# A change to a kernel

A Trainium2 kernel in raw Bass. Each change is traced through the code before it is run; then its result is given, and at the end why.

## The inputs

From the reference program:

~~~python
kernel_name = 'mk_gnn_resnorm_d1_gnn_r16_bf87d7'
_drawn_inputs = setup_inputs
def setup_inputs(seed: int=0):
    np.random.seed(seed)
    _w = jnp.asarray
    def _rec_inputs():
        import jax
        import jax.numpy as jnp
        _gk = jax.random.key(seed)
        x = 0.0002542 + 0.9999 * jax.random.normal(jax.random.fold_in(_gk, 1), (6250, 128), jnp.float32)
        src = jax.random.randint(jax.random.fold_in(_gk, 2), (100000,), 0, 6250, jnp.int32)
        dst = jnp.minimum((6250 * jax.random.uniform(jax.random.fold_in(_gk, 3), (100000,)) ** 2.0).astype(jnp.int32), 99999)
        _o = jnp.argsort(dst, stable=True)
        src = src[_o]
        dst = dst[_o]
        edge_type_4 = jax.random.randint(jax.random.fold_in(_gk, 12), (100000,), 0, 4, jnp.int32)
        return (x, src, dst, edge_type_4)
    x, src, dst, edge_type_4 = _rec_inputs()
    def _L0_gnn_setup():
        import jax, jax.numpy as jnp
        import numpy as np
        N_NODES = 6250
        N_EDGES = 40000
        D = 128
        N_REL = 4
        N_LAYERS = 3
        def _rgcn_conv(x, edge_index, edge_type, W, root, bias):
            src, dst = (edge_index[0], edge_index[1])
            x_src = x[src]
            out = x @ root + bias
            for r in range(N_REL):
                mask = (edge_type == r).astype(x.dtype)
                s = jax.ops.segment_sum(x_src * mask[:, None], dst, num_segments=N_NODES)
                c = jax.ops.segment_sum(mask, dst, num_segments=N_NODES)
                mean = s / jnp.maximum(c, 1.0)[:, None]
                out = out + mean @ W[r]
            return out
        key = jax.random.key(seed)
        k = jax.random.split(key, 6)
        edge_index = jax.random.randint(k[0], (2, N_EDGES), 0, N_NODES, dtype=jnp.int32)
        edge_type = jax.random.randint(k[1], (N_EDGES,), 0, N_REL, dtype=jnp.int32)
        x_init = jax.random.normal(k[2], (N_NODES, D), dtype=jnp.float32)
        scale = 1.0 / np.sqrt(D)
        weights = jax.random.normal(k[3], (N_LAYERS, N_REL, D, D), dtype=jnp.float32) * scale
        roots = jax.random.normal(k[4], (N_LAYERS, D, D), dtype=jnp.float32) * scale
        biases = jax.random.normal(k[5], (N_LAYERS, D), dtype=jnp.float32) * 0.01
        return {'edge_index': edge_index, 'edge_type': edge_type, 'x_init': x_init, 'weights': weights, 'roots': roots, 'biases': biases}
    _L0_gnn_all = _L0_gnn_setup()
    _L0_gnn_in = {k: v for k, v in _L0_gnn_all.items() if k in ('weights', 'roots', 'biases')}
    del _L0_gnn_all
    return {'x': x, 'src': src, 'dst': dst, 'edge_type_4': edge_type_4, 'L0_gnn_weights': _L0_gnn_in['weights'], 'L0_gnn_roots': _L0_gnn_in['roots'], 'L0_gnn_biases': _L0_gnn_in['biases']}
def setup_inputs(seed=0):
    import zlib
    import numpy as np
    out = dict(_drawn_inputs(seed))
    spreads = {}
    factors = {'L0_gnn_biases': 7.639}
    for name, (base, spread) in spreads.items():
        noise = np.random.default_rng([zlib.crc32(name.encode()), seed]).standard_normal(out[name].shape)
        drawn = base * np.exp(spread * noise) if base else spread * noise
        out[name] = jnp.asarray(drawn.astype(out[name].dtype))
    for name, factor in factors.items():
        out[name] = (out[name] * factor).astype(out[name].dtype)
    return out
~~~

## The kernel

This version passes the check below. Parts that the changes do not touch are left out, as marked.

~~~python
import itertools
import math
import numpy as np
import concourse.bass as bass
import concourse.mybir as mybir
from contextlib import ExitStack
F32 = mybir.dt.float32
I32 = mybir.dt.int32
U8 = mybir.dt.uint8
BF16 = mybir.dt.bfloat16
F16 = mybir.dt.float16
F32R = mybir.dt.float32r
ALU = mybir.AluOpType
ACT = mybir.ActivationFunctionType
AX = mybir.AxisListType
P = 128
D = 128
NR = 4
NL = 3
# ... lines 20 to 26 stand in the diff
STRAIGHT = 3
BANK = 4
REACH = 50, 68, 86, 128
STRIDES = 107, 122, 128
LAG, ENDING, BEHIND, SPREAD, TURN, EASE, ROWS = 12.0, 100.0, 20.0, 10.0, 6.0, 4.0, 1.5
CH, PIECE, TAHEAD, LATER = 4, 2, 4, 2
GATHER = 1.36, 1.25
LAST = 10
class Plan:
    def __init__(self, N, E):
        self.N, self.E = N, E
        self.NP = NP = -(-E // RW)
        self.NG = NG = -(-E // 512)
        self.NT = -(-E // P)
        self.NB = NB = -(-N // P)
        node = lambda g: N * (g / NG) ** 2
        self.need = [max(0, int((node(g) - 96) // P)) for g in range(2 * NP)]
        self.win = []
        g = 0
        while len(self.win) < max(WINDOWS):
            h, w = g, len(self.win)
            while h + 1 < NG // 2 and node(h + 1) - node(g) <= SPAN and (w < DENSE or h < g + FOUR):
                h += 1
            if h == g:
                break
            m = (h - g) * 512 * (P if w < DENSE else BUCKET) / N
            c = math.ceil((m + 4.8 * math.sqrt(m)) / P)
            if w >= DENSE and c > 1:
                break
            self.win.append((g, h, c))
            g = h
        self.stride = []
        for a, b, _ in self.win:
            m = node(b) - node(a)
            self.stride.append(min(c for c in STRIDES if c == P or m * (1 + 4.3 / math.sqrt(512 * (b - a))) + 1 <= c))
        self.strides = sorted(set(self.stride))
        self.TH = 4 * g
        self.D = min(DENSE, len(self.win))
        self.NK = -(-N // BUCKET)
        self.parts = [NB if w < self.D else self.NK for w in range(len(self.win))]
        self.slot0, n = [], 0
        self.at, m = [], 0
        for (_, _, c), k in zip(self.win, self.parts):
            self.slot0.append(n)
            self.at.append(m)
            n += c * k
            m += k
        self.NSL, self.WB = n, m
        self.quads = [list(range(a, min(a + 4, self.NK))) for a in range(0, self.NK, 4)]
        self.duos = [list(range(a, min(a + 2, self.NK))) for a in range(0, self.NK, 2)]
        self.W = [min(w, len(self.win)) for w in WINDOWS]
        self.G1 = [self.win[w - 1][1] for w in self.W]
        self.sparse = [list(range(a, NG)) for a in self.G1]
        self.straight = range(self.W[0], self.W[0] + STRAIGHT)
        assert self.straight.stop <= len(self.win)
        self.sparse[0] = list(range(self.win[self.straight.stop - 1][1], NG))
        g = self.sparse[0][0]
        span = [node(h + 1) - node(h) for h in range(2 * NP)]
        self.reach = [min(c for c in REACH if c == P or s * (1 + 5.5 / math.sqrt(512)) + 2 <= c) for s in span]
        self.reach[:g] = [P] * g
        self.reaches = sorted(set(self.reach[g:NG]))
        assert P not in self.reaches
        self.KH = []
        self.most = np.full(2 * NP, 2.0 * FAR, np.float32)
        for w, g in zip(self.W, self.G1):
            last = self.win[w - 1][0]
            k = min(NB, max(int(node(last) + 40) // P + 2, int(node(g) + 40) // P + 1))
            self.most[last] = min(self.most[last], P * (k - 1))
            if g < NG:
                self.most[g] = min(self.most[g], P * k - 1)
            self.KH.append(k)
        self.chunks = [list(range(a, min(a + CH, NB))) for a in range(0, NB, CH)]
        self.pieces = [list(range(a, min(a + PIECE, NB))) for a in range(0, NB, PIECE)]
        self.phases, cur = [], []
        for w, (a, b, _) in enumerate(self.win):
            n = (b - self.win[cur[0]][0]) * 4 if cur else 0
            if cur and (w == self.D or n * self.parts[w] > 110 * NB or len(cur) * self.parts[w] > 256 - self.parts[w]):
                self.phases.append(cur)
                cur = []
            cur.append(w)
        self.phases.append(cur)
        self.binned = [range(self.W[li - 1] if li else 0, self.W[li]) for li in range(NL)]
        self.built = [range(min(b.start, self.D), min(b.stop, self.D)) for b in self.binned]
        self.second = [[(w not in self.binned[li]) and (self.binned[li].start - w) % 2 == 0 for w in range(self.W[li])]
                       for li in range(NL)]
# ... lines 112 to 118 stand in the diff
def constants(N, E):
    pl = Plan(N, E)
    e = np.arange(P, dtype=np.float32)
    return {
        "c_ident": np.eye(P, dtype=np.float32),
        "c_iota": np.tile(e, (P, 1)),
        "c_tri": np.stack([(e[None, :] < e[:, None]), (e[:, None] < e[None, :])], 1).astype(np.float32),
        "c_col": np.stack([N + e, NR * N + e, e, e + P, -e, -(e + P), np.ones(P)], 1).astype(np.float32),
        "c_need": (P * np.array(pl.need, np.float32)).reshape(pl.NP, 2),
        "c_most": np.concatenate([pl.most.reshape(pl.NP, 2), np.array(pl.reach, np.float32).reshape(pl.NP, 2) - 1], 1),
        "c_odd": np.tile(np.concatenate([odd_rows(c, np.float32) for c in pl.reaches]), (P, 1)),
        "c_odd16": np.tile(np.concatenate([odd_rows(NR * c, np.float16) for c in pl.strides]), (P, 1)),
        "c_irep": np.tile(np.repeat(np.arange(max([P] + [c * pl.NB for _, _, c in pl.win]), dtype=np.float16), 4), (P, 1)),
    }
def schedule(pl, R, first, spare):
    land = 2.5
    NPC = len(pl.pieces)
    NX = -(-pl.NB // 4)
    layers = []
    def cost(li, it):
        if it[0] == "X":
            return 0.0, 0.7, 0.7
        if it[0] == "P":
            c, k = pl.win[it[1]][2], pl.parts[it[1]]
            return 4 * (0.12 + c * 0.04), 1.1 + 4 * (0.07 + c * k / 960), 0.8 + 0.2 * c
        if it[0] == "C":
            c, m = pl.win[it[1]][2], len(pl.pieces[it[2]])
            if it[1] in pl.built[li]:
                return m * (0.44 + 0.22 * c), 0.44 * m * c, 1.0 * m
            return m * 0.44, 0.0, 0.4 * m
        if it[0] == "T":
            return 0.3, 0.0, 0.0
        if it[0] in "BD":
            m, half = len(pl.duos[it[2]]), pl.shared[li]
            return (0.23 if it[0] == "B" else 0.46) * m, (0.45 if half else 0.36) * m, (0.3 if half else 0.44) * m
        return {"N": (0.0, 2.0, 0.0), "M": (0.0, 0.0, 0.0), "F": (0.0, 0.7, 0.0), "G": (0.9, 0.6, 0.0)}[it[0]]
    for li in range(NL):
        W, KH, sparse = pl.W[li], pl.KH[li], pl.sparse[li]
        NS = len(sparse)
        ntile = [min(4, pl.NT - 4 * g) for g in sparse]
        gather = GATHER[li > 0]
        start = START_PE if li == 0 else 0.0
        pe = dve = act = start
        pool = START_POOL if li == 0 else 0.0
        arrive, eaten, items = [], [], []
        dense = []
        bins = lambda w: [("P", w, g) for g in range(pl.win[w][0], pl.win[w][1])]
        xs = [("X", li, b) for b in range(NX)]
        if 0 in pl.binned[li]:
            for n, it in enumerate(bins(0)):
                dense.append(it)
# ... lines 170 to 177 stand in the diff
            for k in range(NPC):
                if li and w == 0 and k % 2 == 0:
                    dense.append(("X", li, k // 2))
                dense.append(("C", w, k))
                if k == 6 and w:
                    dense.append(("G", w - 1))
                while nxt and (many - len(nxt)) * (NPC - 6) < many * (k + 1):
                    dense.append(nxt.pop(0))
                if k == NPC - 4:
                    dense.append(("M", w))
                    if w + 1 in pl.binned[li]:
                        dense.append(("N", w + 1))
                if k == NPC - 2 and w + 1 == pl.D and w + 1 < W:
                    dense.append(("T", w + 1, 0))
            dense.append(("F", w))
        ND = len(pl.duos)
        for w in range(pl.D, W):
            nxt = bins(w + 1) if w + 1 in pl.binned[li] else []
            many = len(nxt)
            for k in range(ND):
                if k % 2 == 0 and k // 2 + 1 < len(pl.quads):
                    dense.append(("T", w, k // 2 + 1))
                elif k == ND - 1 and w + 1 < W:
                    dense.append(("T", w + 1, 0))
                dense.append(("B", w, k))
                if k:
                    dense.append(("D", w, k - 1))
                if k == 3:
                    dense.append(("G", w - 1))
                while nxt and (many - len(nxt)) * (ND - 4) < many * (k + 1):
                    dense.append(nxt.pop(0))
                if k == ND - 3:
                    dense.append(("M", w))
                    if w + 1 in pl.binned[li]:
                        dense.append(("N", w + 1))
            dense += [("D", w, ND - 1), ("F", w)]
        dense.append(("G", W - 1))
        pace = max(1.0, (pool + sum(ntile) * gather - start - ENDING) / sum(max(cost(li, it)) for it in dense))
        due = start
        done, late = KH, list(range(KH))
        after = [min([c for c in range(1, W) if pl.need[pl.win[c][0]] > k], default=W) for k in late]
        ready, row_at = [], 0.0
        batch, batches, added = [], [], [0, 0]
        log = [(-1e9, 0)]
        if li == 0:
            items.append(("A", tuple(("Z", w) for w in pl.straight)))
        def summed(it):
            nonlocal batch
            if not batch and len(batches) > 1:
                flush()
            items.append(it)
            batch.append((it, pe))
            if len(batch) >= (BANK if NS - len(eaten) > LAST else 2):
                batches.append(batch)
                batch = []
        def flush():
            b = batches.pop(0)
            items.append(("A", tuple(it for it, _ in b)))
            for it, _ in b:
                added[it[0] == "G"] += 1
            log.append((pe, added[0]))
        def settled():
            m = 0
            while m < len(late) and (added[1] >= after[late[m]] if after[late[m]] < W else added[1] == W and full >= KH):
                m += 1
            return m
        def step_pool():
            nonlocal pool
            n = len(arrive)
            if n >= NS:
                return False
            before = n - R
            if li == 0:
                before = -1 if n < first else n - R
            if before >= len(eaten):
                return False
            pool = max(pool, eaten[before] if before >= 0 else 0.0) + ntile[n] * gather
            arrive.append(pool + land)
            return True
        while True:
# ... lines 258 to 324 left out
            elif nx and (free or nx[0] != "G") and (nx[0] != "C" or li or n >= min(spare, NS)) and (n == NS or (nx[0] == "X" and not li) or due <= pe):
# ... lines 326 to 330 left out
                if nx[0] == "F" and nx[1] + 1 < min(W, pl.D) and not pl.second[li][nx[1]] and not pl.second[li][nx[1] + 1]:
# ... lines 332 to 336 left out
            elif n < NS or dense:
# ... lines 338 to 342 left out
                elif not step_pool():
                    assert nx
# ... lines 345 to 353 left out
def rgcn_kernel(nc, x, src, dst, typ, weights, roots, biases, c_ident, c_iota, c_tri, c_col, c_need,
                c_most, c_odd, c_odd16, c_irep, out):
    N, E = x.shape[0], src.shape[0]
    pl = Plan(N, E)
# ... lines 358 to 360 left out
    NK = NR * N
# ... lines 362 to 375 left out
    W = len(pl.win)
    NCH, NPC = len(pl.chunks), len(pl.pieces)
# ... lines 378 to 381 left out
    wbase = [sum(pl.W[:li]) for li in range(NL)]
# ... lines 383 to 387 left out
    assert set(pl.stride[:pl.D]) == {pl.stride[0]}
    DN, NKB, NQD, ND = pl.D, pl.NK, len(pl.quads), len(pl.duos)
    CUT = 4 * pl.win[DN - 1][1]
# ... lines 391 to 410 left out
    for li, items in enumerate(layers):
        for n, it in enumerate(items):
# ... lines 413 to 420 left out
            elif it[0] == "C" and it[1] in pl.built[li]:
# ... lines 422 to 451 left out
    for li, items in enumerate(layers):
# ... lines 453 to 455 left out
    piece_no, chunk_no = {}, {}
    for li, items in enumerate(layers):
        for it in items:
            if it[0] == "C":
                piece_no[li, it] = len(piece_no)
                chunk_no.setdefault((li, it[1], it[2] // 2), len(chunk_no))
    cbase = [sum(1 for l, _ in piece_no if l < li) for li in range(NL)]
# ... lines 463 to 465 left out
    f_no = {(li, ("F", w)): wbase[li] + w for li in range(NL) for w in range(pl.W[li])}
    pairs, first_of, of_block, last_of = [], {}, {}, {}
    for li, it in ((li, it) for li, items in enumerate(layers) for it in items):
        if it[0] == "C" and it[1] in pl.built[li]:
            _, w, k = it
            first_of[it] = len(pairs)
            for i in pl.pieces[k]:
                of_block[w, i] = len(pairs)
                pairs += [(w, i, j) for j in range(pl.win[w][2])]
            first_of[it, "end"] = last_of[w] = len(pairs)
    batch_of, batches = {}, []
    for v, (w, _, _) in enumerate(pairs):
        if not batches or len(batches[-1]) == 4 or pairs[batches[-1][0]][0] != w:
            batches.append([])
        batch_of[v] = (len(batches) - 1, len(batches[-1]))
        batches[-1].append(v)
    ctx = ExitStack()
    with ctx:
        sb = lambda name, shape, dt=F32: ctx.enter_context(nc.sbuf_tensor(name, shape, dt))
        ps = lambda name, shape: ctx.enter_context(nc.psum_tensor(name, shape, F32))
        sem = lambda name: ctx.enter_context(nc.semaphore(name))
        ctx.enter_context(nc.allow_non_contiguous_dma("the biases and the rows' edges, one element a partition"))
        Y = [nc.dram_tensor(f"ytab{i}", [NK, D], F32).ap() for i in range(2)]
        h_dram = [x] + [nc.dram_tensor(f"hrows{li}", [N, D], F32).ap() for li in range(1, NL)]
        acc_dram = nc.dram_tensor("acc_dram", [(NB + 1) * P, D], F32).ap()
        NC = -(-(NK + P) // P)
        cnt_dram = nc.dram_tensor("cnt_dram", [NC * P, 1], F32).ap()
        w_dram = [nc.dram_tensor(f"w_dram{w}", [NR, pl.stride[w]], F32).ap() for w in range(W)]
        small_counts = [w > 0 and pl.win[w][2] <= 2 for w in range(DN)]
        a_dram = [nc.dram_tensor(f"a_dram{w}", [P, NB * KD], U8 if small_counts[w] else F16).ap() for w in range(DN)]
        kept = [g for g in range(NG) if g >= min(pl.G1[1:])]
        s_dram = {g: nc.dram_tensor(f"s_dram{g}", [P, 4 * (pl.reach[g] + 1)], F32).ap() for g in kept}
        stores, loads = {}, {}
        for n, (li, g) in enumerate(sgroups):
            if li == 0 and g in s_dram:
                stores[n] = 16 * (1 + sum(m % NS == n % NS for m in stores))
            if li:
                loads[n] = 16 * (1 + sum(m % NS == n % NS for m in loads))
        ident, iota = sb("ident", [P, P]), sb("iota", [P, P])
        dumpc = sb("dumpc", [P, 7])
        ident16 = sb("ident16", [P, P], F16)
        rows3 = lambda z, n: z.rearrange("p (a c) -> p a c", a=3)[:, :, 0:(n + 1) // 3]
        run3 = lambda z: z.rearrange("p (a c) -> p a c", a=3)
        odd_f, odd_h = sb("odd_f", [P, sum(c + 4 for c in pl.reaches)]), sb("odd_h", [P, sum(NR * c + 4 for c in pl.strides)], F16)
        key_at = [sum(NR * c + 4 for c in pl.strides[:j]) for j in range(len(pl.strides))]
        keys_of = {c: rows3(odd_h[:, o:o + NR * c + 4], NR * c) for o, c in zip(key_at, pl.strides)}
        odd_at = [sum(c + 4 for c in pl.reaches[:j]) for j in range(len(pl.reaches))]
        odd_of = {c: rows3(odd_f[:, o:o + c + 4], c) for o, c in zip(odd_at, pl.reaches)}
        irep = sb("irep", [P, 4 * max([P] + width)], F16)
        need_t, most_t = sb("need_t", [NP, 2]), sb("most_t", [NP, 4])
        ends = sb("ends", [NP, 2, 2, 2])
        cin = sb("cin", [NP, 2, 2])
        chk = sb("chk", [NP, 8])
        viol = sb("viol", [P, 4])
        basew = sb("basew", [P, W + 1])
        starts = [g for g, _, _ in pl.win] + [pl.win[-1][1]]
        cfirst = sb("cfirst", [NP, 2, NR])
        cfi = sb("cfi", [NP, 3, 2, 2], I32)
        cf4 = sb("cf4", [NR, 2, NP])
        delta, most_w, over_by = sb("delta", [P, W]), sb("most_w", [P, W]), sb("over_by", [P, W])
        flag_i = sb("flag_i", [1, 1], I32)
        flagf = sb("flagf", [1, 2])
        brow = sb("brow", [1, 2, NP], I32)
        idxc = sb("idxc", [P, NT4], I32)
        relc, wc = sb("relc", [P, NT4]), sb("wc", [P, NT4])
        val0, val1 = sb("val0", [P, TH], F16), sb("val1", [P, TH])
        colc = sb("colc", [P, TH], F16)
        place = sb("place", [P, 2, TH], F16)
        B = sb("node", [P, NW])
        wt = sb("wt", [P, NL, NR, D])
        rt = sb("rt", [P, NL, D])
        bt = sb("bt", [P, NL])
        ring = sb("ring", [P, R * 512])
        slot_size = [4 * P if b in XS else 4 * (max(pl.reaches) + 1) for b in range(NS)]
        slot_at = [sum(slot_size[:b]) for b in range(NS + 1)]
        S = sb("S", [P, slot_at[NS]])
        flat = lambda a, b: S[:, slot_at[a]:slot_at[b]]
        tri = flat(2, 5)[:, NT4:NT4 + 2 * P].rearrange("p (a c) -> p a c", a=2)
        lower, upper = tri[:, 0, :], tri[:, 1, :]
# ... lines 545 to 556 stand in the diff
        recr, reck = sb("recr", [P, NSL], F16), sb("reck", [P, NSL])
        WB = pl.WB
        OH = max(NO * (KD + 2) // 2 + NQ * 2 * P, 2 * 2 * 4 * P)
        PBW = 8 * P + 12 * max(width)
        vsize = max(NR * P + OH + NPB * PBW // 2, 4 * WB + 4 * TH + 4 * (NP + 2) + TH // 2)
        with nc.sbuf_tensor("V", [P, vsize], F32) as V:
            pass
        sb("V_products", [P, NR * P])
        oT = sb("oT", [P, 2, 2, 4 * P], F32R)
        sb("V_rest", [P, vsize - NR * P - 2 * 2 * 4 * P])
        cap, tot, offs, adj = (V[:, i * WB:(i + 1) * WB] for i in range(4))
        blk, tmpi, tmp2 = (V[:, 4 * WB + i * TH:4 * WB + (i + 1) * TH].bitcast(I32) for i in range(3))
        relw = V[:, 4 * WB + 3 * TH:4 * WB + 4 * TH]
        rowt = V[0:2, 4 * WB + 4 * TH:4 * WB + 4 * TH + 4 * (NP + 2)].rearrange("r (a b c) -> r a b c", a=2, b=2)
        blk16 = V[:, 4 * WB + 4 * TH + 4 * (NP + 2):4 * WB + 4 * TH + 4 * (NP + 2) + TH // 2].bitcast(F16)
        ms = V[:, 0:NR * P]
        vfree = 4 * WB + 4 * TH + 4 * (NP + 2) + TH // 2
        in_v = (NR * P + OH + NPB * PBW // 2 - vfree) // P
        in_s = 4 * len(XS)
        in_w = in_s + in_v
        ohk = V[:, NR * P:NR * P + NO * (KD + 2) // 2].bitcast(F16).rearrange("p (v c) -> p v c", v=NO)[:, :, 0:KD + 1]
        ohs = V[:, NR * P + OH - NQ * 2 * P:NR * P + OH].bitcast(F16).rearrange("p (b c i) -> p b c i", b=NQ, i=4)
        by4 = lambda z: z.rearrange("p (c i) -> p c i", i=4)
        pb = V[:, NR * P + OH:NR * P + OH + NPB * PBW // 2].bitcast(F16).rearrange("p (v c) -> p v c", v=NPB)
        pbp = lambda v: by4(pb[:, v, 0:4 * P])
        pbn = lambda v: by4(pb[:, v, 4 * P:8 * P])
        pbc = lambda v, n: by4(pb[:, v, 8 * P:8 * P + 8 * n])
        pbe = lambda v, n: by4(pb[:, v, 8 * P + 8 * max(width):8 * P + 8 * max(width) + 4 * n])
        st = sb("st", [P, 4, 6])
        mv = sb("mv", [P, 4, 2])
        sd = sb("sd", [P, 4])
        rs = sb("rs", [P, 4])
        relmax = st[0:NP, 0, 0:2]
        epst = sb("epst", [P, 1])
        zx = yst[:, :, 0:NR * D].rearrange("p s (j f) -> p s j f", f=D)
        scn = pl.SCN
        RX = RW + 2
        early = 10 * RX + (scn + 1) // 2
        room = early + P + 2 * (NP + 2)
        KX = [NR * pl.stride[w] for w in pl.straight]
        tail_at, OX = room + NB * P, max(KX) + 2
        with nc.sbuf_tensor("rows", [P, tail_at + NOX * OX], F32) as U:
            pass
        okx = [U[:, tail_at + b * OX:tail_at + (b + 1) * OX] for b in range(NOX)]
        xe = [flat(s, s + 1)[:, 0:k] for s, k in zip(XS, KX)]
        xn = U[:, room:room + NB * P].rearrange("p (k f) -> p k f", f=D)
        onesf = U[:, early:early + P]
        carry = U[0:2, early + P:early + P + 2 * (NP + 2)].rearrange("r (a c) -> r a c", a=2)
        row = lambda i, dt=F32: U[0:NP, i * RX:i * RX + RW].bitcast(dt)
        a_src, a_typ, a_idx, a_dstf, a_rel = row(0, I32), row(1, I32), row(3), row(4), row(5)
        a_dstx = U[0:NP, 2 * RX:3 * RX].bitcast(I32)
        a_dst = a_dstx[:, 1:RW + 1]
        odd, upper2, own, vB, vA = row(0, I32), row(1, I32), row(7), row(8), row(9)
        T0, T1, T2 = row(3), row(4), row(5)
        mine, high, low, a_w = row(5, I32), row(8, I32), row(9, I32), row(6)
        sc = U[:, 10 * RX:10 * RX + (scn + 1) // 2].bitcast(F16)
        m16 = U[:, 6 * RX:6 * RX + (scn + 1) // 2].bitcast(F16)
        mask0 = ring[:, 0:(scn + 1) // 2].bitcast(F16)
        brep = U[:, 3 * RX:3 * RX + (scn + 1) // 2].bitcast(F16)
        rep_of = lambda i: brep[:, 0:pl.span[i] * pl.parts[pl.phases[i][0]]].rearrange("p (b t) -> p b t", t=pl.span[i])
        xs = sb("xs", [P, 2, NB, D], F32R)
        with nc.sbuf_tensor("afull", [P, AF, PIECE, KD], F32R) as afull:
            pass
        gs = sb("gs", [P, 2, 2 * 2 * D], F32R)
        okb = sb("okb", [P, 6, NR * P + 2], F32R)
        over = 2 * 4 * D + 6 * (NR * P + 2)
        if over < AF * PIECE * KD:
            sb("afull_rest", [P, AF * PIECE * KD - over])
        over = max(over, AF * PIECE * KD)
        aring = sb("aring", [P, AS, CH, KD], F16)
        def counts(w, s):
            if small_counts[w]:
                return aring[:, s].rearrange("p i c -> p (i c)").bitcast(U8)[:, 0:CH * KD].rearrange("p (i c) -> p i c", c=KD)
            return aring[:, s]
        rest = tail_at + NOX * OX - (2 * NB * P + over + AS * CH * KD // 2)
        if rest > 0:
            sb("rest", [P, rest])
        psGR, psRB = ps("psGR", [P, 512]), ps("psRB", [P, 512])
        psG, psR = psGR[:, 0:P], psRB[:, 0:P]
# ... lines 636 to 640 left out
        assert RW == 1024
# ... lines 642 to 647 left out
        def x_row(j):
# ... lines 649 to 652 left out
            if j < in_t:
                l, r = divmod(j - in_w, NR + 1)
                return wt[:, 1 + l, r, :] if r < NR else rt[:, 1 + l, :]
# ... lines 656 to 658 left out
        names = ("s_e0 s_e1 s_e2 s_k0 s_k1 s_c s_x0 s_x1 s_x2 s_b s_w0 s_w1 s_fill s_idx s_dst s_tot s_prod s_end s_car s_aw s_vio "
                 "s_tp s_tev s_fl s_small s_sm s_st s_xt s_pb s_pc s_pv s_pu "
                 "s_ym s_rm s_yev s_rev s_tA s_tV s_S s_pe s_acc s_fin s_sq s_sd s_no s_v2 s_v3 "
                 "s_mask s_copy s_rep s_bd s_oh s_dn s_fd s_fp s_wd s_mb s_xa s_cv tSP tPE tACT tDVE tPOOL gd gp s_xw s_n1 "
# ... lines 663 to 729 left out
        def sync_engine(e):
# ... lines 731 to 755 left out
            assert n2 == N_E2
# ... lines 757 to 761 left out
            e.dma_start(wt[:, 1:3].rearrange("i l r o -> i (l r) o"), weights[1:3].rearrange("l r i o -> i (l r) o")).then_inc(q["s_w1"], 16)
# ... lines 763 to 788 left out
        def sp_fast(e):
            last_piece = {cc: piece_no[li, ("C", w, min(2 * k + 1, NPC - 1))] for (li, w, k), cc in chunk_no.items()}
            def load_chunk(li, w, k):
                cc = chunk_no[li, w, k]
                if cc >= AS:
                    e.wait_ge(q["s_cv"], last_piece[cc - AS] + 1)
# ... lines 795 to 815 left out
            for li, items in enumerate(layers):
                order = [(w, k) for w in range(min(pl.W[li], DN)) if w not in pl.built[li] for k in range(NCH)]
# ... lines 818 to 856 left out
                for it in items:
# ... lines 858 to 889 left out
                    elif it[0] == "C":
# ... lines 891 to 893 left out
                        if w in pl.built[li] and piece_no[li, it] == last_piece[cc]:
                            e.wait_ge(q["s_cv"], last_piece[cc] + 1)
                            e.dma_start(a_view(w, k), counts(w, cc % AS)[:, 0:len(pl.chunks[k]), :]).then_inc(s_as[cc % AS], 16)
                        while li and order and last_piece[chunk_no[li, 0, 0] + loaded - AS] <= piece_no[li, it] + TAHEAD:
# ... lines 898 to 975 left out
        def pe_block(e, li, k):
# ... lines 977 to 986 left out
            e.matmul(y_bank(li, k)[0:bw[k], :], h, wt[:, li].rearrange("i r o -> i (r o)"),
# ... lines 988 to 1037 left out
        def tensor_engine(e):
# ... lines 1039 to 1089 left out
            assert NPH == 4
# ... lines 1091 to 1125 left out
        def pe_turned(e, v):
            e.wait_ge(q["s_xe"], v + 1)
            for r in range(NR):
                c = pl.stride[pl.straight[v]]
                last = e.matmul(psRB[:, v * P:v * P + c], wt[:, 0, r, :], xe[v][:, r * c:(r + 1) * c], start=(r == 0), stop=(r == NR - 1))
            last.then_inc(q["s_xg"], 1)
        def pe_fast(e):
# ... lines 1133 to 1136 left out
            for li, items in enumerate(layers):
                for pos, it in enumerate(items):
# ... lines 1139 to 1161 left out
                    elif it[0] == "C":
# ... lines 1163 to 1169 left out
                    elif it[0] == "G":
# ... lines 1171 to 1173 left out
                        for r in range(NR):
                            c = pl.stride[it[1]]
                            last = e.matmul(o, wt[:, li, r, :], ms[:, r * c:(r + 1) * c], start=(r == 0), stop=(r == NR - 1))
# ... lines 1177 to 1185 left out
        def pe_bins(e, w, g):
            a, b, _ = pl.win[w]
            n, v = width[w], g % NPB
            if g == a and w:
                e.wait_ge(q["s_n1"], w)
                li = [li for li in range(NL) if w in pl.binned[li]][0]
                taken = [v for v in range(pl.W[li]) if pl.second[li][v]]
# ... lines 1193 to 1204 left out
        def pe_chunk(e, li, it):
            _, w, kc = it
            cc = piece_no[li, it]
# ... lines 1208 to 1215 left out
            built = w in pl.built[li]
            bank = banks_of(li, w)
            def dense(slot, i, t_at, ends):
                m = bw[i]
                a = afull[0:m, slot, i % PIECE, :]
                if built:
# ... lines 1222 to 1226 left out
            if not built:
                e.wait_ge(q["s_cv"], cc + 1)
# ... lines 1229 to 1242 left out
            while kc == NPC - 1 and behind:
# ... lines 1244 to 1306 left out
        def scalar_engine(e):
            e.dma_start(ident[:], c_ident).then_inc(q["s_c"], 16)
            e.dma_start(xn[:, 0:nxt0, :], x[0:nxt0 * P, :].rearrange("(k p) f -> p k f", p=P)).then_inc(q["s_x0"], 16)
            e.dma_start(wt[:, 0], weights[0].rearrange("r i o -> i r o")).then_inc(q["s_w0"], 16)
# ... lines 1311 to 1356 left out
            assert fresh == [2, 3] and len(pl.phases) == 4
# ... lines 1358 to 1375 left out
        def act_fast(e):
# ... lines 1377 to 1398 left out
            for li, items in enumerate(layers):
                order = [it for it in items if it[0] == "C"]
                turned = set()
                def turn(it):
                    if it in turned or it[1] in pl.built[li]:
                        return
                    turned.add(it)
                    n, cc, m = piece_no[li, it], chunk_no[li, it[1], it[2] // 2], len(pl.pieces[it[2]])
# ... lines 1407 to 1411 left out
                    e.activation(afull[:, n % AF, 0:m, :], counts(it[1], cc % AS)[:, o:o + m, :], ACT.Copy).then_inc(q["s_cv"], 1)
# ... lines 1413 to 1423 left out
                for pos, it in enumerate(items):
                    if held and (it[0] in "ELXFPBY" or widened >= LATER or (it[0] == "C" and it[1] in pl.built[li])):
# ... lines 1426 to 1452 left out
                    elif it[0] == "F" and it[1] + 1 == DN and it[1] + 1 < pl.W[li]:
                        if not by_dve(*spread):
                            e.wait_ge(q["s_dn"], piece_no[li, ("C", it[1], NPC - 1)] + 1)
                            apart(*spread)
                        spread = None
                    elif it[0] == "C" and it[1] not in pl.built[li]:
                        n = it[1] * NPC + it[2]
# ... lines 1460 to 1462 left out
                    elif it[0] == "C" and it[1] in pl.built[li]:
                        _, w, kc = it
                        n, cc = piece_no[li, it], chunk_no[li, w, kc // 2]
# ... lines 1466 to 1478 left out
                        e.activation(counts(w, cc % AS)[:, half:half + m, :], afull[:, n % AF, 0:m, :], ACT.Copy).then_inc(q["s_cv"], 1)
# ... lines 1480 to 1495 left out
        def vector_engine(e):
# ... lines 1497 to 1573 left out
            def rank_scan(i):
# ... lines 1575 to 1580 left out
                if i == 0:
                    e.tensor_copy(basew[:], psGR[:, 400:400 + W + 1])
# ... lines 1583 to 1615 left out
            def records():
# ... lines 1617 to 1624 left out
                link(e.tensor_tensor(delta[:], basew[:, 1:W + 1], basew[:, 0:W], ALU.subtract))
# ... lines 1626 to 1628 left out
                for c, ws in itertools.groupby(range(W), lambda w: pl.stride[w]):
# ... lines 1630 to 1749 left out
        def dve_fast(e):
# ... lines 1751 to 1799 left out
            built = [0]
            def onehots(upto):
                while built[0] < min(upto, len(pairs)):
                    v = built[0]
# ... lines 1804 to 1817 left out
                    built[0] += 1
            def ahead(li, pos):
                for it in layers[li][pos:]:
                    if it[0] == "C":
                        if it[1] in pl.built[li]:
# ... lines 1823 to 1855 left out
            def take(w):
                n, o = width[w], pl.slot0[w] * 1
                e.wait_ge(q["s_pu"], pl.win[w][1])
                e.tensor_scalar(recr[:, o:o + n], psB[:, 0:n], -1.0, None, ALU.add)
                e.tensor_scalar(reck[:, o:o + n], psB[:, n:2 * n], -1.0, None, ALU.add)
                g = starts[w + 1]
                link(e.tensor_scalar(cnt[:], iota[0:NR, :], delta[0:NR, w:w + 1], cf4[:, g % 2, g // 2:g // 2 + 1],
                                     ALU.is_equal, ALU.mult))
                g = starts[w]
                link(e.tensor_tensor(cnt[:, 0:1], cnt[:, 0:1], cf4[:, g % 2, g // 2:g // 2 + 1], ALU.max))
                link(e.scalar_tensor_tensor(cnt[:], psB[0:NR, 3 * P:4 * P], 1.0, cnt[:], ALU.max, ALU.max))
                link(e.reciprocal(weights_of(w), cnt[:]))
                e.sem_inc(q["s_n1"], 1)
            def compare(li, it):
                n, m = quad_no[li, it[1], it[2]], len(pl.quads[it[2]])
                e.wait_ge(q["s_bt"], n + 1)
                slot_free(e, n)
                for b in range(2):
                    last = e.tensor_scalar(oT[:, n % 2, b, 0:m * P], tbank(t_of[li, it])[:, 0:m * P], dumpc[:, 2 + b:3 + b], None,
                                           ALU.is_equal)
                last.then_inc(q["s_ot"], 1)
            duos = [(w, k) for _, w, k in duo_no]
            def keys(n):
                w, k = duos[n]
                if n > 2:
                    e.wait_ge(q["s_bdn"], n - 2)
                for j, b in enumerate(pl.duos[k]):
                    at = pl.slot0[w] + b
                    c = pl.stride[w]
                    last = e.tensor_scalar(run3(okb[:, n % 3 * 2 + j, 0:NR * c + 1]), keys_of[c], reck[:, at:at + 1], None, ALU.is_equal)
                last.then_inc(q["s_ok"], 1)
            for n in range(SHEAD):
                build(n)
            y_stored(e, 0)
            e.wait_ge(q["s_xpe"], in_w)
            bins(0)
            lb, pending, spread = 0, None, None
            for li, items in enumerate(layers):
                for pos, it in enumerate(items):
                    if pending and it[0] != "C":
                        last_stage2(*pending)
                        pending = None
                    if it[0] == "S":
                        n = sbase[li] + it[1]
                        if n + SHEAD < sbase[1]:
                            build(n + SHEAD)
                        ahead(li, pos)
                    elif it[0] == "A":
                        add(li, it[1])
                    elif it[0] == "P":
                        if it[2] + 1 < pl.G1[-1]:
                            bins(it[2] + 1)
                        ahead(li, pos)
                    elif it[0] == "N":
                        take(it[1])
                    elif it[0] == "C" and it[1] in pl.built[li]:
                        onehots(first_of[it, "end"])
                    elif it[0] == "R":
                        k = it[1]
                        e.wait_ge(q["s_acc"], added(li, pos))
                        b = B[:, P * k:P * k + bw[k]]
                        e.tensor_scalar(b, b, 0.0, None, ALU.max).then_inc(q["s_xt"], 1)
                    elif it[0] == "X":
                        parts = x_parts(e, it)
                        e.wait_ge(q["s_xa"], x_no[it] + 1)
                        for o, s_in in parts:
                            last = e.tensor_tensor(o(1), s_in, o(0), ALU.subtract)
                        last.then_inc(q["s_xw"], 1)
                    elif it[0] == "F":
                        w = it[1]
                        f = f_no[li, it]
                        ahead(li, pos)
                        if w < DN:
                            e.wait_ge(q["s_dn"], piece_no[li, ("C", w, NPC - 1)] + 1)
                        else:
                            e.wait_ge(q["s_bdn"], duo_no[li, w, ND - 1] + 1)
                        e.wait_ge(q["s_mb"], 16 * (f + 1))
                        o = ms[:, 0:NR * pl.stride[w]]
                        e.tensor_tensor(o, banks_of(li, w)[:, 0:NR * pl.stride[w]], o, ALU.mult).then_inc(q["s_fd"], 1)
                        if w + 1 == DN and w + 1 < pl.W[li]:
# ... lines 1936 to 1941 stand in the diff
                    elif it[0] == "B":
                        _, w, k = it
                        if k + 1 < ND or w + 1 < pl.W[li]:
                            keys(duo_no[li, w, k] + 1)
                        if spread:
                            if by_dve(*spread):
                                compare(*spread)
                            spread = None
                    elif it[0] == "L":
                        last_stage(lb, it)
                        pending = (lb, it)
                        lb += 1
            if pending:
                last_stage2(*pending)
        steps = []
        def step(who, fn, dma=False):
            steps.append((who, fn, dma))
        def loop(n, body):
            outer = list(steps)
            steps.clear()
            body()
            inner = list(steps)
            steps[:] = outer
            steps.append(("loop", n, inner))
            assert inner[0][0] == "DVE"
            step("DVE", lambda e, i: e.memset(g_junk, 0.0))
        g_idx, g_sidx = (cinvr[:, 0, 8 + c:9 + c].bitcast(I32) for c in range(2))
        g_cols = cinvr[:, 0, 0:7]
        g_key, g_pri, g_mul, g_f, g_t, g_w, g_junk = (g_cols[0:1 if c == 6 else P, c:c + 1] for c in range(7))
        g_m, g_ml, g_kb = (flat(0, 1)[:, c * P:(c + 1) * P] for c in range(3))
        g_x, g_comb = (flat(1, 2)[:, c * P:(c + 1) * P] for c in range(2))
        keyc = relc
        def dve(fn):
            step("DVE", fn)
        def equal_keys(limit, dump):
            dve(lambda e, i: e.tensor_scalar(g_kb, iota[:], 0.0, g_key, ALU.mult, ALU.add))
            step("PE", lambda e, i: e.transpose(psT[1][:, 0:P], g_kb, ident[:]))
            dve(lambda e, i: e.tensor_scalar(g_m, psT[1][:, 0:P], g_key, None, ALU.is_equal))
            dve(lambda e, i: e.tensor_tensor(g_ml, g_m, lower, ALU.mult))
            dve(lambda e, i: e.tensor_reduce(g_pri, g_ml, AX.X, ALU.add))
            dve(lambda e, i: e.tensor_scalar(g_f, g_pri, 0.0, None, ALU.is_equal))
            dve(lambda e, i: e.scalar_tensor_tensor(g_f, g_key, float(limit), g_f, ALU.is_lt, ALU.mult))
            dve(lambda e, i: e.scalar_tensor_tensor(g_t, g_key, dumpc[:, dump:dump + 1], g_f, ALU.subtract, ALU.mult))
            dve(lambda e, i: e.tensor_tensor(g_sidx, g_t, dumpc[:, dump:dump + 1], ALU.add))
        def count_tile():
            dve(lambda e, i: e.tensor_copy(g_key, keyc[:, bass.ds(i, 1)]))
            equal_keys(NK, 1)
            dve(lambda e, i: e.tensor_reduce(g_mul, g_m, AX.X, ALU.add))
            step("POOL", lambda e, i: e.indirect_dma_start(
                cnt_dram, bass.IndirectOffsetOnAxis(ap=g_sidx, axis=0), g_mul, None,
                compute_op=ALU.add), True)
        def weigh_tile():
            dve(lambda e, i: e.tensor_copy(g_key, keyc[:, bass.ds(i, 1)]))
            dve(lambda e, i: e.tensor_scalar(g_idx, g_key, float(NK - 1), None, ALU.min))
            step("POOL", lambda e, i: e.indirect_dma_start(
                g_mul, None, cnt_dram, bass.IndirectOffsetOnAxis(ap=g_idx, axis=0)), True)
            dve(lambda e, i: e.tensor_scalar(g_mul, g_mul, 1.0, None, ALU.max))
            dve(lambda e, i: e.reciprocal(g_mul, g_mul))
            dve(lambda e, i: e.scalar_tensor_tensor(g_mul, g_key, float(NK), g_mul, ALU.is_lt, ALU.mult))
            dve(lambda e, i: e.tensor_copy(wc[:, bass.ds(i, 1)], g_mul))
        def sum_tile(li):
            dve(lambda e, i: e.tensor_copy(g_idx, idxc[:, bass.ds(i, 1)]))
            dve(lambda e, i: e.tensor_copy(g_key, dstc[:, bass.ds(i, 1)]))
            dve(lambda e, i: e.tensor_copy(g_w, wc[:, bass.ds(i, 1)]))
            step("POOL", lambda e, i: e.indirect_dma_start(
                g_x, None, Y[li % 2], bass.IndirectOffsetOnAxis(ap=g_idx, axis=0)), True)
            dve(lambda e, i: e.tensor_scalar(g_x, g_x, g_w, None, ALU.mult))
            equal_keys(N, 0)
            step("PE", lambda e, i: e.matmul(psG, g_m, g_x, start=True, stop=True))
            dve(lambda e, i: e.tensor_copy(g_comb, psG))
            step("POOL", lambda e, i: e.indirect_dma_start(
                acc_dram, bass.IndirectOffsetOnAxis(ap=g_sidx, axis=0), g_comb, None,
                compute_op=ALU.add), True)
        def general_steps():
            acc3 = acc_dram.rearrange("(k p) f -> p k f", p=P)
            big = U[:, 0:NB * P].rearrange("p (k f) -> p k f", f=D)
            dve(lambda e, i: e.memset(U[:, 0:NB * P], 0.0))
            step("SP", lambda e, i: e.dma_start(cnt_dram.rearrange("(p c) a -> p (c a)", p=P), U[:, 0:NC]), True)
            dve(lambda e, i: e.tensor_scalar(U[:, NB * P:NB * P + NT4].bitcast(I32), idxc[:], NR - 1, None, ALU.bitwise_and))
            dve(lambda e, i: e.scalar_tensor_tensor(keyc[:], dstc[:], float(NR), U[:, NB * P:NB * P + NT4].bitcast(I32), ALU.mult, ALU.add))
            loop(NT, count_tile)
            loop(NT, weigh_tile)
            for li in range(NL):
# ... lines 2025 to 2029 left out
                for k in range(NB):
# ... lines 2031 to 2034 left out
                    if li < 2:
                        ln = li + 1
                        dve(lambda e, i, blk=blk: e.tensor_scalar(blk, blk, 0.0, None, ALU.max))
                        step("PE", lambda e, i, blk=blk, w=w, ln=ln: e.matmul(
                            psY[0][0:w, :], blk, wt[:, ln].rearrange("i r o -> i (r o)"), start=True, stop=True))
# ... lines 2040 to 2099 left out
                e.sem_inc(token["DVE"], 1)
# ... lines 2101 to 2122 left out
~~~

## The check

Each version is built for the chip and then run in the instruction-level simulator with its race detector on. The run must end, and the outputs must be finite and agree with the reference within bounds. A version can fail by a data race, a semaphore race, a deadlock, NaN or inf, wrong values, a read of memory that it has not written, or a refusal by the build. The simulator fills memory that was never written with NaN and refuses most reads of bytes that still belong to an earlier tile. The race detector takes semaphore waits and drains, with what follows from them, as order. Queue order serves between TensorE's matmuls and transposes, except in the row-tile case below; on another engine it does not order a compute instruction's write after an earlier compute instruction's read, whatever the distance. It also counts as data races, when nothing orders them, two engines on one PSUM bank and 32-partition quadrant, reads included; two matmuls from different row tiles of one tiling mode into one bank and quadrant; and two Pool instructions in which different Q7 cores both read or both write the same 16 partitions, the cores being counted from each operand's start partition. A wait on an engine's compute instruction covers its earlier compute instructions. Most reads of SBUF or PSUM bytes last written under another tensor's name are refused, padding included.

## Change 1, to the kernel above

~~~diff
--- before.py
+++ after.py
@@ -20,7 +20,7 @@
 RW = 1024
 FAR = 1000000
 EPS = 1e-5
-WINDOWS = (5, 13, 15)
+WINDOWS = (7, 14, 15)
 DENSE, FOUR, BUCKET = 5, 4, 256
 SPAN = 116
 START_PE, START_POOL = 185.0, 90.0
@@ -112,7 +112,6 @@
         self.shared = [len(b) > 2 for b in self.binned]
         self.span = [4 * (self.win[p[-1]][1] - self.win[p[0]][0]) for p in self.phases]
         self.SCN = max(n * self.parts[p[0]] for n, p in zip(self.span, self.phases))
-        assert self.W[0] <= self.D
 def odd_rows(n, kind):
     w = (n + 1) // 3
     return np.pad(np.arange(n + 1, dtype=kind).reshape(3, w), ((0, 0), (0, 1))).ravel()
@@ -170,8 +169,6 @@
                 if n % 2 and xs:
                     dense.append(xs.pop(0))
             dense += xs + [("N", 0)]
-        for w in range(pl.D, W):
-            assert li
         for w in range(min(W, pl.D)):
             nxt = bins(w + 1) if w + 1 in pl.binned[li] else []
             many = len(nxt)
@@ -545,12 +542,13 @@
         dstc = flat(2, 5)[:, 0:NT4]
         yst = sb("yst", [P, YS, (NR + 1) * D])
         tmask = sb("tmask", [P, TH, NR], F16)
-        cinvr = sb("cinvr", [P, -(-DN // 3), P])
-        quarter = lambda w: 32 * (w % 3 if w < DN else (w - DN) % 3)
-        assert W - DN <= 3 * NR
+        cinvr = sb("cinvr", [P, -(-pl.W[0] // 3), P])
+        quarter = lambda w: 32 * (w % 3)
+        NCI = 3 * -(-pl.W[0] // 3)
+        assert W - NCI <= 3 * NR
         def weights_of(w):
             a = quarter(w)
-            return cinvr[a:a + NR, w // 3, :] if w < DN else wt[a:a + NR, 0, (w - DN) // 3, :]
+            return cinvr[a:a + NR, w // 3, :] if w < NCI else wt[a:a + NR, 0, (w - NCI) // 3, :]
         cnt = sb("cnt", [NR, P])
         xidx = sb("xidx", [P, NXT], I32)
         nkey, nwc = sb("nkey", [P, NXT]), sb("nwc", [P, NXT])
@@ -1936,6 +1934,8 @@
                             if by_dve(*spread):
                                 compare(*spread)
                             spread = None
+                            if w in pl.built[li]:
+                                e.wait_ge(q["s_cv"], piece_no[li, ("C", w, NPC - 1)] + 1)
                             keys(duo_no[li, DN, 0])
                     elif it[0] == "T":
                         spread = li, it
~~~

### Trace

**Step 1. The hunks.**
1. `WINDOWS` (5, 13, 15) becomes (7, 14, 15). This moves `W`, `G1`, `KH`, `most`, `straight`, `sparse`, `binned`, `built`, `second`, `kept`, `KX` and `OX`.
2. `assert self.W[0] <= self.D` goes.
3. The loop holding `assert li` goes, so layer 0 may run "T", "B" and "D" items.
4. `cinvr` becomes `[P, ceil(W[0]/3), P]`; `quarter`, `NCI` and `weights_of` follow.
5. DVE, at the "F" of window DN-1, gains a wait on `s_cv` before `keys` writes `okb`, if that window is built.

**Step 2. Windows by hand.** NG = 196, so node(g) = 0.1627 g². The ends are 26, 37, 45, 52, 58 for the dense windows, then 62, 66, 70, 74, 78, 82, 86, 90, 93, 96. That is 15 windows. `win` depends only on `max(WINDOWS)`, still 15, so widths, slots and TH = 384 stay. For w >= 5, m is at most 83.9 and c at most ceil(127.8/128) = 1, so none breaks off.

The phases come out as [0], [1,2,3], [4], [5..14], which agrees with `len(pl.phases) == 4`. `fresh` is defined in lines left out.

**Step 3. Do the straight windows still fit?** They move from 5..7 to 7..9. Their spans are 88.5, 93.7 and 98.9 nodes; times 1.095 plus 1 they ask for 97.9, 103.6 and 109.3, so the strides are 107, 107, 122. Previously all three were 107. `KX` is 428, 428, 488, within a slot of 4*P = 512. `pe_turned` uses `c = pl.stride[pl.straight[v]]` and `psRB[:, v * P:v * P + c]`, which ends at 2*128+122 = 378 of 512 columns. NR*c+1 = 489 = 3*163, so a split into three holds. Mixed strides are legal in every printed line; the okx writer is left out. `OX` grows from 430 to 490.

**Step 4. Groups and stores.** `sparse[0]` now begins at 78 (before at 70). Reaches from 78 to 195 run from 50 to 86, as before, and P is absent, so that assertion holds. `kept` begins at 93, and `sparse[0]` covers it, so each `s_dram[g]` is stored before a later load. KH is 7, 12, 13; most[62] = 768 and most[66] = 895, against nodes near 625 and 709. The margins are comfortable.

**Step 5. Where do the reciprocal weights go?** NCI = 3*ceil(7/3) = 9. Windows 0 to 8 use `cinvr[a:a+4, w//3]`, index at most 2 of 3. Windows 9 to 14 use `wt[a:a+4, 0, (w-9)//3]`, index 0 or 1. Since 9 % 3 = 0, `quarter` gives three distinct bases 0, 32, 64 within each index, so no two windows collide. W-NCI = 6 <= 12.

Does any write reach `wt[:, 0]` while layer 0 reads it? Windows 5 and 6 are taken in layer 0, and both go to `cinvr`. The first write to `wt` is take(9), listed in layer 1 during window 8, after the multiplications of windows 0 to 7 in that layer. Those DVE steps wait on PE through `s_dn` and `s_bdn`, and a wait on PE covers its earlier layer-0 matmuls with `wt[:, 0]`. The write is ordered.

**Step 6. Layer 0's new item list.** At w = 4, `nxt = bins(5)`, "M" 4 and "N" 5 follow, and at k = NPC-2 comes ("T", 5, 0); then "C" NPC-1 and "F" 4. In the sparse loop w = 5 emits G 4 at k = 3 and N 6; w = 6 emits G 5; the end emits G 6. Layer 1 gets N 7 at w = 6. Every window is binned once and taken once. `duo_no` gains 2*13 layer-0 duos; `keys` counts by global n, so n = 26 in layer 1 waits `s_bdn` 24.

**Step 7. oT over the one-hots.** `oT` starts at NR*P for 2048 words, exactly where `ohk` and `ohs` live; OH is at least 2048, so `pb` stays clear. In layer 0 window 4 is still built from the one-hots. Does `compare` overwrite them early? DVE waits `s_dn` for ("C", 4, NPC-1) in "F" first; at "F", where `by_dve` is false, ACT waits the same before `apart`. PE's reads of all one-hots precede that increment, and no pairs remain for w >= 5. Ordered on both engines.

**Step 8. okb over afull.** In layer 0 the last built pieces sit in `afull`, read by PE and by ACT's `e.activation(counts(...), afull[...], ACT.Copy).then_inc(q["s_cv"], 1)`. `s_dn` does not cover ACT's copy of the last piece, so that read would race with `keys`. The added wait asks for `piece_no + 1` of window 4's last piece. A wait on an ACT instruction covers its earlier ones, so all its copies are behind it. `gs` is written later, after PE's "B" work.

Can this wait hang? On ACT, `held` work is flushed at any built "C" and at "F", which come no later than the ACT branch for F 4. SP's store waits only on `s_cv` there. No printed line makes that last copy depend on DVE's `keys`, so no cycle shows.

**Step 9. Back from okb to afull in layer 1.** ACT's `turn` in layer 1 now overwrites `okb` and `gs` of window 6. The wait that guards it lies in left-out lines 1407 to 1411. Layers 1 to 2 make the same transition, but whether the guard is general or tied to one layer is not printed. It remains open.

**Step 10. PSUM in layer 0.** T 5 is issued while window 4 is still being built. `tbank`, `banks_of` and the build banks are left out, so a collision can be neither shown nor excluded. `shared` stays True, True, False. `second` changes to 1, 3, 5 in layer 1 and 0, 2, ..., 12 in layer 2. In layer 2 window 0 is now a second one; layer 1's last take is before F 13, whose `s_fd` PE needs for G 13, so `psB` has been read by then. The Trainium skill's PSUM page makes any two engines on one bank and quadrant at the same time an error, so this is the place where a hidden lapse would count.

**Step 11. Space.** `cinvr` gains 512 bytes a partition; `rows` gains 240 bytes per okx buffer. The growth is small and the total cannot be formed.

**Step 12. Weighing.** The three obstacles to sparse windows in layer 0 that show in print (`wt[:, 0]` still in use, the one-hots under `oT`, and ACT's late read of `afull`) are each closed. The riskiest new access is `keys` writing `okb` in layer 0, closed by the `e.wait_ge(q["s_cv"], ...)` line. What remains is the unseen guard of layer 1's `turn` and the bank map; a lapse there would be a data race. The forecast is a pass, with a race as the runner-up.

Verdict before the run: it passes the check (chance of passing: 64 in 100).

### Result

The version passed the check. It also gave the right result on a Trainium2 chip.

## Why change 1 passed

A near version failed with a data race:

~~~text
RaceCondition: Single-core race (core 0)
WRITE(okb) without proper synchronization with prior op READ(afull) which is Activation instruction #936, but this WRITE is only synchronized with Activation instructions through #935.
Prior Instruction I-22827 : ACT Activation wait:S[s_tA]>=258 out=[dt.uint8@aring_set+3904:[[11712, 128], [1, 488]]] in=[dt.float32r@afull_set+3904:[[5856, 128], [1, 488]], 0, 1, 0] func=ActivationFunctionType.Copy  update:S[s_cv]++1
[cut]
~~~

From that version to this one:

~~~diff
--- before.py
+++ after.py
@@ -1935,4 +1935,6 @@
                                 compare(*spread)
                             spread = None
+                            if w in pl.built[li]:
+                                e.wait_ge(q["s_cv"], piece_no[li, ("C", w, NPC - 1)] + 1)
                             keys(duo_no[li, DN, 0])
                     elif it[0] == "T":
~~~

Layer 0 now runs a sparse window straight after building window 4, so `keys` writes `okb` where `afull` still holds that build's pieces. DVE's wait on `s_dn` covers PE, but ACT also reads `afull`, in `e.activation(counts(w, cc % AS)..., afull[:, n % AF, 0:m, :], ACT.Copy).then_inc(q["s_cv"], 1)`.

The near version lacked only `e.wait_ge(q["s_cv"], piece_no[li, ("C", w, NPC - 1)] + 1)`. Its message names ACT #936, reading `afull` from element 3904 for 488 elements. The row of 5856 fits AF 6, PIECE 2, KD 488, so this is slot 4, first block. Window 4's last piece has number 124, and 124 % 6 = 4; with 49 blocks it holds one block. DVE was ordered only through #935, one copy short.

`gs` takes words 0 to 1023, so `okb`'s sixth row spans 3594 to 4107 and overlaps that read. That row is written by `keys(2)`, likely the pair; `if n > 2` gives it no `s_bdn` wait.

The added wait asks for 125 before the first `keys`, so every copy is covered. The deciding rule is in the message: a write must be synchronized with the prior ACT read. In the kernel before the change, `assert self.W[0] <= self.D` kept sparse windows out of layer 0.

The trace in hindsight. The forecast was right, and step 8 decided it: `s_dn` does not cover ACT's last copy, and the new `s_cv` wait does. The near version's message confirms that exact pair of tensors. Step 1 is wrong on one name: `built` does not move, since `min(b.start, self.D)` and `min(b.stop, self.D)` give windows 0 to 4 in layer 0 and none in layers 1 and 2, before the change and after it. Recounted and found to hold: the 15 window ends, the phases, KX 428, 428, 488, KH 7, 12, 13, NCI 9, the 26 layer-0 duos, and the 512 and 240 bytes.

Steps 9 and 10 left the guard of layer 1's `turn` and the bank map open because their lines are left out; the simulator pass settles both for the checker, and the right chip result shows no harm in that run. Step 8's claim of no cycle rested partly on unseen ACT lines; the run ended, which settles it.

To carry over. When a change lets a phase start earlier over memory shared under another name, list every engine that still reads the old tensor, and check that the first new write waits for each one's last read, not only for the main consumer's.
